# Layer 1 row selection: all one-hot pick matrices built on one engine, with a single ready counter

A Trainium2 kernel in raw Bass, reviewed for correctness before it was run.

## The reference

~~~python
import numpy as np
import jax
import jax.numpy as jnp
def _softmax(x, axis=-1):
    return jax.nn.softmax(x, axis=axis)
def _gelu(x):
    return jax.nn.gelu(x, approximate=True)
def _silu(x):
    return jax.nn.silu(x)
def _sigmoid(x):
    return jax.nn.sigmoid(x)
def _layernorm(x, axis=-1, eps=1e-05):
    m = jnp.mean(x, axis=axis, keepdims=True)
    v = jnp.var(x, axis=axis, keepdims=True)
    return (x - m) / jnp.sqrt(v + eps)
def _scatter_add(tgt, idx, src, axis=0):
    return tgt.at[idx].add(src)
def _segment_sum(src, seg, n):
    return jax.ops.segment_sum(src, seg, n)
kernel_name = 'mk_gnn_preln_d2_gnn_r8_14eea4'
def setup_inputs(seed: int=0):
    np.random.seed(seed)
    _w = jnp.asarray
    def _rec_inputs():
        import jax
        import jax.numpy as jnp
        _gk = jax.random.key(seed)
        x = -0.0005121 + 1.001 * jax.random.normal(jax.random.fold_in(_gk, 1), (12500, 32), jnp.float32)
        src = jax.random.randint(jax.random.fold_in(_gk, 2), (400000,), 0, 12500, jnp.int32)
        dst = jax.random.randint(jax.random.fold_in(_gk, 3), (400000,), 0, 12500, jnp.int32)
        _o = jnp.argsort(dst, stable=True)
        src = src[_o]
        dst = dst[_o]
        edge_attr_32 = 0.000216709 + 1.00012 * jax.random.normal(jax.random.fold_in(_gk, 11), (400000, 32), jnp.float32)
        edge_attr_4 = 0.000714719 + 1.00021 * jax.random.normal(jax.random.fold_in(_gk, 12), (400000, 4), jnp.float32)
        edge_weight = 0.000452788 + 0.999756 * jax.random.normal(jax.random.fold_in(_gk, 14), (400000,), jnp.float32)
        return (x, src, dst, edge_attr_32, edge_attr_4, edge_weight)
    x, src, dst, edge_attr_32, edge_attr_4, edge_weight = _rec_inputs()
    def _L0_gnn_setup():
        import jax, jax.numpy as jnp
        import numpy as np
        N_NODES = 12500
        N_EDGES = 200000
        D_FEAT = 32
        key = jax.random.key(seed)
        k1, k2, k3 = jax.random.split(key, 3)
        x = jax.random.normal(k1, (N_NODES, D_FEAT), dtype=jnp.float32)
        a = jax.random.randint(k2, (2, N_EDGES), 0, N_NODES, dtype=jnp.int64)
        e = jax.random.normal(k3, (N_EDGES,), dtype=jnp.float32)
        return {'x': x, 'a': a, 'e': e}
    _L0_gnn_all = _L0_gnn_setup()
    _L0_gnn_in = {k: v for k, v in _L0_gnn_all.items() if k in ()}
    del _L0_gnn_all
    def _L1_gnn_setup():
        import jax, jax.numpy as jnp
        import numpy as np
        MUL = 8
        N_NODES = 12500
        N_EDGES = 100000
        EDGE_DIM = 32
        MLP_DIM = 64
        W_NUMEL = 4 * MUL * MUL
        ALPHA = 0.25
        C110 = 1.0 / np.sqrt(3.0)
        SI_SCALE = 1.0 / np.sqrt(MUL)
        key = jax.random.key(seed)
        ks = jax.random.split(key, 10)
        node_attr = jax.random.normal(ks[0], (N_NODES, 4 * MUL), dtype=jnp.float32)
        edge_index = jax.random.randint(ks[1], (2, N_EDGES), 0, N_NODES, dtype=jnp.int64)
        edge_sh = jax.random.normal(ks[2], (N_EDGES, 4), dtype=jnp.float32)
        edge_feat = jax.random.normal(ks[3], (N_EDGES, EDGE_DIM), dtype=jnp.float32)
        W1 = jax.random.normal(ks[4], (EDGE_DIM, MLP_DIM), dtype=jnp.float32) / np.sqrt(EDGE_DIM)
        b1 = jnp.zeros((MLP_DIM,), dtype=jnp.float32)
        W2 = jax.random.normal(ks[5], (MLP_DIM, W_NUMEL), dtype=jnp.float32) / np.sqrt(MLP_DIM)
        b2 = jnp.zeros((W_NUMEL,), dtype=jnp.float32)
        si_w0 = jax.random.normal(ks[6], (MUL, MUL), dtype=jnp.float32)
        si_w1 = jax.random.normal(ks[7], (MUL, MUL), dtype=jnp.float32)
        return {'node_attr': node_attr, 'edge_index': edge_index, 'edge_sh': edge_sh, 'edge_feat': edge_feat, 'W1': W1, 'b1': b1, 'W2': W2, 'b2': b2, 'si_w0': si_w0, 'si_w1': si_w1}
    _L1_gnn_all = _L1_gnn_setup()
    _L1_gnn_in = {k: v for k, v in _L1_gnn_all.items() if k in ('W1', 'b1', 'W2', 'b2', 'si_w0', 'si_w1')}
    del _L1_gnn_all
    return {'x': x, 'src': src, 'dst': dst, 'edge_attr_32': edge_attr_32, 'edge_attr_4': edge_attr_4, 'edge_weight': edge_weight, 'L1_gnn_W1': _L1_gnn_in['W1'], 'L1_gnn_b1': _L1_gnn_in['b1'], 'L1_gnn_W2': _L1_gnn_in['W2'], 'L1_gnn_b2': _L1_gnn_in['b2'], 'L1_gnn_si_w0': _L1_gnn_in['si_w0'], 'L1_gnn_si_w1': _L1_gnn_in['si_w1']}
def reference(x, src, dst, edge_attr_32, edge_attr_4, edge_weight, L1_gnn_W1, L1_gnn_b1, L1_gnn_W2, L1_gnn_b2, L1_gnn_si_w0, L1_gnn_si_w1):
    import jax
    import jax.numpy as jnp
    def _L0_gnn_ref(x, a, e):
        import jax, jax.numpy as jnp
        import numpy as np
        N_NODES = 12500
        N_EDGES = 200000
        D_FEAT = 32
        src = a[0]
        tgt = a[1]
        msgs = x[src] * e[:, None]
        out = jax.ops.segment_sum(msgs, tgt, num_segments=x.shape[0])
        return out
    def _L1_gnn_ref(node_attr, edge_index, edge_sh, edge_feat, W1, b1, W2, b2, si_w0, si_w1):
        import jax, jax.numpy as jnp
        import numpy as np
        MUL = 8
        N_NODES = 12500
        N_EDGES = 100000
        EDGE_DIM = 32
        MLP_DIM = 64
        W_NUMEL = 4 * MUL * MUL
        ALPHA = 0.25
        C110 = 1.0 / np.sqrt(3.0)
        SI_SCALE = 1.0 / np.sqrt(MUL)
        n = node_attr.shape[0]
        e = edge_sh.shape[0]
        h = jax.nn.relu(edge_feat @ W1 + b1)
        w = (h @ W2 + b2).reshape(e, 4, MUL, MUL)
        w_000, w_011, w_101, w_110 = (w[:, 0], w[:, 1], w[:, 2], w[:, 3])
        s = node_attr[:, :MUL]
        v = node_attr[:, MUL:].reshape(n, MUL, 3)
        src, dst = (edge_index[0], edge_index[1])
        s_e = s[src]
        v_e = v[src]
        sh0 = edge_sh[:, 0]
        sh1 = edge_sh[:, 1:4]
        m0 = ALPHA * (jnp.einsum('ei,eio->eo', s_e * sh0[:, None], w_000) + C110 * jnp.einsum('eim,em,eio->eo', v_e, sh1, w_110))
        m1 = ALPHA * (jnp.einsum('ei,em,eio->eom', s_e, sh1, w_011) + jnp.einsum('eim,eio->eom', v_e * sh0[:, None, None], w_101))
        out0 = jax.ops.segment_sum(m0, dst, num_segments=n)
        out1 = jax.ops.segment_sum(m1.reshape(e, MUL * 3), dst, num_segments=n).reshape(n, MUL, 3)
        out0 = out0 + SI_SCALE * (s @ si_w0)
        out1 = out1 + SI_SCALE * jnp.einsum('nim,io->nom', v, si_w1)
        return jnp.concatenate([out0, out1.reshape(n, MUL * 3)], axis=-1)
    edge_index = jnp.stack([src, dst])
    h = jnp.maximum(_layernorm(x, axis=-1), 0.0)
    x = x + _L0_gnn_ref(h, edge_index, edge_weight)
    h = jnp.maximum(_layernorm(x, axis=-1), 0.0)
    x = x + _L1_gnn_ref(h, edge_index, edge_attr_4, edge_attr_32, L1_gnn_W1, L1_gnn_b1, L1_gnn_W2, L1_gnn_b2, L1_gnn_si_w0, L1_gnn_si_w1)
    return x
_drawn_inputs = setup_inputs
def setup_inputs(seed=0):
    import zlib
    import numpy as np
    out = dict(_drawn_inputs(seed))
    spreads = {'L1_gnn_b1': (0.0, 0.1), 'L1_gnn_b2': (0.0, 0.1)}
    factors = {}
    for name, (base, spread) in spreads.items():
        noise = np.random.default_rng([zlib.crc32(name.encode()), seed]).standard_normal(out[name].shape)
        drawn = base * np.exp(spread * noise) if base else spread * noise
        out[name] = jnp.asarray(drawn.astype(out[name].dtype))
    for name, factor in factors.items():
        out[name] = (out[name] * factor).astype(out[name].dtype)
    return out
~~~

## The kernel before

This version passed the check below.

Parts that the change does not touch are left out, as marked.

~~~python
from contextlib import ExitStack
import concourse.bass as bass
from concourse import mybir
P = 128
G = 6
SUP = G * P
HALF = SUP // 2
WIN = 32
R0 = 6
R1 = 6
MUL = 8
D = 4 * MUL
HID = 64
BLK = MUL * MUL
WN = 4 * BLK
PC = 5 * MUL
VEC = 2 * MUL
TILE = MUL * PC + 3 * MUL
C110 = 3 ** -0.5
PEG = 3
PERIOD = 3
EXTRA = 2
SLOTS = PERIOD + EXTRA
BATCH = PERIOD
RING1 = 3
GB = 7
GT = G - 1
PAIR = 2
JG = 4
EPS = 1e-5
# ... lines 31 to 34 left out
ALU = mybir.AluOpType
ACT = mybir.ActivationFunctionType
AX = mybir.AxisListType.X
def largest_divisor(n, most):
    return max(k for k in range(1, most + 1) if n % k == 0)
def gnn_two_layers(nc, x, src_t, src_pe, src_last, dst_flat, dst_t, ew_t, ft_sh, sh_one, w1_2, b1_2, w2_2, si_mat, iota,
                   rows, ident, stacked, b2_2, marks, out):
    N = x.shape[0]
    T = src_t.shape[1]
    S = T // G
    NP = largest_divisor(N, 125)
    J = N // NP
    GR = J // JG
    GU = largest_divisor(GR, 5)
    CH = GR // GU
    SPP = largest_divisor(S, 125)
    SK = S // SPP
    NPE = src_pe.shape[0]
    KP = largest_divisor(NPE, P)
    KK = NPE // KP
    NWIN = -(-N // WIN)
    AW = NWIN * WIN + WIN
    NC = -(-N // (GB * P))
    KD = NC * GB * D
    DIV_BITS, DIV_BY = 10, 147
    assert NC * D <= 512 and GB == 7
    assert all((k * DIV_BY) >> DIV_BITS == k // GB for k in range(-(-N // P)))
    assert TILE + WIN + GB <= 384 and J % JG == 0 and S // R0 >= 2 and GU >= 2 and J * D - NC * D >= R1 // 2 * (HALF + 2 * G * 4) + 2 * HALF + 2 * G * MUL * 5 + G * WIN
    assert AW % 2 == 0 and R0 % PERIOD == 0 and NPE == S + EXTRA * (S // PERIOD) and S % R0 == 0 and S % R1 == 0
    def gathered_by_pool(r):
        return GT - 1 if r % PERIOD < EXTRA else GT
    def first_pick(b, r):
        return b * (R0 // PERIOD * SLOTS) + r // PERIOD * SLOTS + 2 * (r % PERIOD) - SLOTS
    def picks_of(r):
        return G - gathered_by_pool(r)
    def extra_row(b, r):
        return b * (R0 // PERIOD * EXTRA) + r // PERIOD * EXTRA + r % PERIOD
    def nth(b, r):
        return (b - 1) * R1 + r
    def pick_by_act(r):
        return r % 2 == 1
    def pick_turn(b, r):
        return (b - 1) * (R1 // 2) + r // 2 + 1
    def whole_by_pool(s):
        return s is not None and s < PERIOD
    def arrivals0(b, r):
        return 16 * (b * gathered_by_pool(r) + (G if r < PERIOD else gathered_by_pool(r)))
    def keys0(b, r):
        return b * 32 + (32 if r >= PERIOD else 0)
    def arrivals(b, r):
        return 16 * (G + b * GT)
    def before(b, r, ring, k):
        return b + (r - k) // ring, (r - k) % ring
    with ExitStack() as ctx:
        def sb(name, shape, dt=F32):
            return ctx.enter_context(nc.sbuf_tensor(name, shape, dt))
        def psum(name, shape):
            return ctx.enter_context(nc.psum_tensor(name, shape, F32))
        def sem(name):
            return ctx.enter_context(nc.semaphore(name))
        def sems(name, ring):
            return [sem(f"{name}{r}") for r in range(ring)]
        h0_dram = nc.dram_tensor("h0_table", [N, D], F32).ap()
        h1_dram = nc.dram_tensor("h1_table", [N, D], F32).ap()
        base_dram = nc.dram_tensor("base_table", [S], I32).ap()
        key_dram = nc.dram_tensor("key_table", [NPE, 1, P], F32).ap()
        span_dram = nc.dram_tensor("span_table", [S], I32).ap()
# ... lines 102 to 182 left out
        picked_ps = hp_ps[:, 0:NC * D]
        key1 = feat
        group1_hot = sb("group1_hot", [P, NC])
        group1_prod = squares[:, 0:NC * D].rearrange("p (d c) -> p d c", d=D)
        group_hot, group_of = sb("group_hot", [P, NC]), sb("group_of", [P, NPE])
        x_in = sems("x_in", CH)
        dst_in, dstt_in, iota_in, const_in, part_in = (
            sem(n) for n in ("dst_in", "dstt_in", "iota_in", "const_in", "part_in"))
        key_cut, key_out, consts_ready = sem("key_cut"), sem("key_out"), sem("consts_ready")
        groups_cut = sem("groups_cut")
        reduced, table_ready, tab_out, tab_in, rel_ready = (
            sem(n) for n in ("reduced", "table_ready", "tab_out", "tab_in", "rel_ready"))
        cleared, ones_set = sem("cleared"), sem("ones_set")
        w2_scaled, bias_step, bias_ready = sem("w2_scaled"), sem("bias_step"), sem("bias_ready")
        norm_step, squared, rectified = (sems(n, CH) for n in ("norm_step", "squared", "rectified"))
        var_ready, std_ready, h_ready, h_out = (sem(n) for n in ("var_ready", "std_ready", "h_ready", "h_out"))
        act_staged, pool_staged, folded, added = ([sem(f"{n}{layer}") for layer in (0, 1)] for n in (
            "act_staged", "pool_staged", "folded", "added"))
        res_out, dve_staged = sem("res_out"), sem("dve_staged")
        by_pool, by_act = ((2, 3), (3,)), ((0, 1), (0,))
        si_scaled, feat_staged, turned, turned_copied, si_done, si_added = (
            sem(n) for n in ("si_scaled", "feat_staged", "turned", "turned_copied", "si_done", "si_added"))
        idx0_ready, z0_in = (sems(n, R0) for n in ("idx0_ready", "z0_in"))
        idx_in, ew_in = ([sem(f"{n}{part}") for part in ("first", "rest")] for n in ("idx_in_", "ew_in_"))
        msg0_ready, sum0_ready, acc0_done = sem("msg0_ready"), sem("sum0_ready"), sem("acc0_done")
        keys_in = sems("keys_in", R0 // BATCH)
        table_padded, split_act, split_dve = (sem(n) for n in ("table_padded", "split_act", "split_dve"))
        table_in = sems("table_in", 2)
        pick_ready, picked, group_step, selected = (
            sem(n) for n in ("pick_ready", "picked", "group_step", "selected"))
        keys1_in = sems("keys1_in", R1 // BATCH)
        table1_in, split1_act, split1_dve = sem("table1_in"), sem("split1_act"), sem("split1_dve")
        pick1_by_dve, pick1_by_act, rows_off, picked1, group1_step, selected1 = (
            sem(n) for n in ("pick1_by_dve", "pick1_by_act", "rows_off", "picked1", "group1_step", "selected1"))
        idx1_ready, z1_in = (sems(n, R1) for n in ("idx1_ready", "z1_in"))
        ft_in = sems("ft_in", R1 // 2)
        hidpre_ready, hid_ready, wts_ready, wts_used = (
            sem(n) for n in ("hidpre_ready", "hid_ready", "wts_ready", "wts_used"))
        last_wts_used, half_ready, bias_put = sem("last_wts_used"), sem("half_ready"), sem("bias_put")
        scalars_ready, coef_ready, hot1_ready, near_ready = (
            sem(n) for n in ("scalars_ready", "coef_ready", "hot1_ready", "near_ready"))
        prod_step, msg1_ready, sum1_ready, sum1_reduced, sum1_folded, acc1_done = (
            sem(n) for n in ("prod_step", "msg1_ready", "sum1_ready", "sum1_reduced", "sum1_folded", "acc1_done"))
        def supertiles(eng, ring, body, lag=0, written_out=0):
            full = S // ring - written_out
            for s in range(ring):
                body(0, s, s)
            with eng.Fori(1, full) as b:
                for r in range(ring):
# ... lines 232 to 234 left out
        def groups(eng, body):
            for k in range(GU):
                body(k, k, True, 0)
            if GR > GU:
                with eng.Fori(1, GR // GU) as g:
                    for k in range(GU):
                        body(g * GU + k, k, False, g)
        assert JG * D == P and G == 6 and 4 * WN == 1024 and R1 == 2 * BATCH == 2 * RING1 and SLOTS >= RING1
        def stage_chunk(op, c, js, staged):
            for j in js:
# ... lines 245 to 258 left out
        NR = len(in_rows(NP))
# ... lines 260 to 264 left out
        def _(sp):
# ... lines 266 to 303 left out
            def load_keys(b, r, s):
# ... lines 305 to 308 left out
                sp.dma_start(key[:, r:r + count, :],
                             key_dram[bass.ds(n, count)].rearrange("s a e -> a s e").to_broadcast([P, count, P])
                             ).then_inc(keys_in[r // BATCH], 16)
                if count == BATCH:
                    extra = R0 + extra_row(0, r)
                    sp.dma_start(key[:, extra:extra + EXTRA, :],
                                 key_dram[bass.ds(extra_row(b, r) + S, EXTRA)].rearrange("s a e -> a s e")
                                 .to_broadcast([P, EXTRA, P])).then_inc(keys_in[r // BATCH], 16)
            def load0(b, r, s):
                if s == 0:
# ... lines 319 to 343 left out
            def load1(b, r, s):
                n = b * R1 + r
                if r % 2 == 0:
                    if s is None or s >= R1:
                        sp.wait_ge(hidpre_ready, n - R1 + 2)
                        sp.nop(nofuse=True)
                        sp.wait_ge(msg1_ready, n - R1 + 2)
                        sp.nop(nofuse=True)
                    pair = s // 2 if s is not None else b * (R1 // 2) + r // 2
                    sp.dma_start(ft_sh_sb[:, r // 2, :], ft_sh[pair]).then_inc(ft_in[r // 2], 16)
                if r >= R1 - 2 and (s is None or s - r + R1 < S):
                    at = 0 if r == R1 - 2 else BATCH
                    if s == R1 - 2:
                        sp.wait_ge(turned, GR)
                        sp.wait_ge(h_out, 32 * CH * NR)
                        load_blocks(h1_dram, 0, N // P).then_inc(table1_in, 16)
                        if N % P:
                            load_last_block(h1_dram).then_inc(table1_in, 16)
                    if s is None or s >= R1:
                        for t in (at + 1, at + 2):
                            sp.wait_ge(pick1_by_act if pick_by_act(t) else pick1_by_dve, pick_turn(b, t))
                            sp.nop(nofuse=True)
                    sp.dma_start(key1[:, at:at + BATCH, :], key_dram[bass.ds(n - r + R1 + at, BATCH)].rearrange("s a e -> a s e")
                                 .to_broadcast([P, BATCH, P])).then_inc(keys1_in[at // BATCH], 16)
            supertiles(sp, R1, load1, written_out=1)
            wide_loads(1, [(ft_sh_sb[0:2 * D, 0, 0:HALF], ft_sh[:, :, 0:HALF].rearrange("s (q k) e -> (s q) k e", q=2)),
                           (ft_sh_sb[:, 0, HALF:HALF + G * 4], sh_one)])
            for c in range(CH):
                cols = slice(c * GU * JG * D, (c + 1) * GU * JG * D)
                sp.wait_ge(added[1], c + 1)
                for lot in in_rows(NP):
                    sp.dma_start(out.rearrange("(p j) d -> p (j d)", p=NP)[lot, cols], x_sb[lot, cols]).then_inc(res_out, 16)
            sp.wait_ge(res_out, 16 * CH * NR)
        @block.gpsimd
        def _(pool):
            pool.memset(one_sb[:], 1.0).then_inc(ones_set, 1)
            pool.memset(ones_sb[:], 1.0).then_inc(ones_set, 1)
            def gathers(ring, rows, idx_ready, z_in, used, tiles_of):
                def gather(b, r, s):
                    n = b * ring + r
                    pool.wait_ge(idx_ready[r], b + 1)
                    if s is None or s >= ring:
                        pool.nop(nofuse=True)
                        pool.wait_ge(used, n - ring + 1)
                    pool.nop(nofuse=True)
                    for u in range(tiles_of(r, s)):
                        pool.indirect_dma_start(
# ... lines 391 to 393 left out
            def scale_chunk(turn, c):
                pool.wait_ge(rectified[c], turn + 1)
                pool.nop(nofuse=True)
                pool.wait_ge(norm_step[c], turn * 5 + 5)
                pool.nop(nofuse=True)
                pool.tensor_tensor(chunk_columns(big, c), chunk_columns(big, c),
                                   chunk_stats(st_inv, c).unsqueeze(2).to_broadcast([NP, J // CH, D]), ALU.mult
# ... lines 401 to 441 left out
        def _(act):
# ... lines 443 to 446 left out
            def square(turn, c):
                act.wait_ge(norm_step[c], turn * 5 + 3)
                nc.scalar.activation(chunk_columns(squares, c), chunk_columns(big, c), ACT.Square).then_inc(squared[c], 1)
                act.wait_ge(squared[c], turn + 1)
                nc.scalar.activation(chunk_columns(big, c), chunk_columns(big, c), ACT.Relu).then_inc(rectified[c], 1)
            def copy_indices(n, r, ready):
                nc.scalar.activation(idx[:, r, :], idx_all[:, bass.ds(n * G, G)], ACT.Copy).then_inc(ready[r], 1)
            def clear(cols):
                nc.scalar.activation(acc[:, cols], one_sb[0:D].to_broadcast([D, AW // 2]), ACT.Copy, scale=0.0).then_inc(cleared, 1)
            act.wait_ge(ones_set, 2)
            clear(slice(0, AW // 2))
# ... lines 458 to 477 left out
            nc.scalar.activation(iota_ps, iota_sb[:], ACT.Copy).then_inc(consts_ready, 1)
            nc.scalar.activation(rows_ps, rows_sb[:], ACT.Copy).then_inc(consts_ready, 1)
            act.wait_ge(table_ready, 2)
            nc.scalar.dma_start(base_dram.rearrange("(p k) -> p k", p=SPP), least_i[:]).then_inc(tab_out, 16)
# ... lines 482 to 485 left out
            act.wait_ge(tab_out, 32)
            nc.scalar.dma_start(base_bc[:], base_dram.rearrange("(a s) -> a s", a=1).to_broadcast([P, S])).then_inc(tab_in, 16)
            nc.scalar.dma_start(base_row[:], base_dram.rearrange("(a s) -> a s", a=1)).then_inc(tab_in, 16)
            nc.scalar.dma_start(span_row, span_dram.rearrange("(a s) -> a s", a=1)).then_inc(tab_in, 16)
            clear(slice(AW // 2, AW))
            act.wait_ge(const_in, 16 * 8)
            nc.scalar.activation(si_sb[:], si_raw, ACT.Copy, scale=MUL ** -0.5).then_inc(si_scaled, 1)
            for t, n in ((w2_sb[:], MUL), (b2_sb, 2 * MUL)):
                cols = t.rearrange("p (i c) -> p i c", i=n)[:, :, 0:MUL]
                nc.scalar.activation(cols, cols, ACT.Copy, scale=C110).then_inc(w2_scaled, 1)
            def weigh(b, r, s):
                n = b * R0 + r
# ... lines 498 to 530 left out
            def stage_feat(n, k, first, g):
                if k == 0:
                    act.wait_ge(h_ready, g + CH + 1)
                    if not first:
                        act.nop(nofuse=True)
                if not first:
                    act.wait_ge(turned, n - GU + 1)
                    act.nop(nofuse=True)
                nc.scalar.activation(feat[0:NP, k], big[0:NP, bass.ds(n * JG * D, JG * D)], ACT.Copy
                                     ).then_inc(feat_staged, 1)
# ... lines 541 to 544 left out
            def si_copies(n, k, first, g):
                stage_feat(n, k, first, g)
                if not first or k >= 1:
                    copy_turned(n - 1, (k - 1) % GU)
            groups(act, si_copies)
            copy_turned(GR - 1, GU - 1)
            def relu_hidden(q):
                return nc.scalar.activation(hid[:, q], hidden_ps, ACT.Relu, bias=b1_sb[:])
            def scale_rows(n, r, q):
                nc.scalar.activation(scalars[:, q], z[:, r].rearrange("p g (i c) -> p g i c", c=4)[:, :, :, 0], ACT.Copy
                                     ).then_inc(scalars_ready, 1)
                for u in range(G):
                    last = nc.scalar.activation(coef[:, q, u, :, 1:5], z[:, r, u, :].rearrange("p (i c) -> p i c", c=4),
                                                ACT.Copy, scale=sh_of(r)[:, u, 0:1])
                last.then_inc(coef_ready, 1)
            def rows_away(b, t, s):
                act.wait_ge(keys1_in[t // BATCH], b * 16)
                if s is None or s + 4 >= R1 + RING1:
                    act.wait_ge(picked1, nth(b, t) - RING1 + 1)
                off = pick[:, t % RING1]
                for blk in range(GB):
                    last = nc.scalar.activation(off[:, blk, :], key1[:, t], ACT.Abs, scale=-1.0, bias=rows_sb[:, blk:blk + 1])
                last.then_inc(rows_off, 1)
                act.wait_ge(rows_off, pick_turn(b, t))
                nc.scalar.activation(off, off.bitcast(F32), ACT.Relu, scale=-1.0, bias=one_sb[:]).then_inc(pick1_by_act, 1)
            def edge_rows(b, r, s):
                n = b * R1 + r
                def prepare(m, bv, v, t):
                    act.wait_ge(hidpre_ready, m + 1)
                    if t is None or t >= 2:
                        act.wait_ge(wts_ready, m - 1)
                    relu_hidden(v % 2).then_inc(hid_ready, 1)
                    act.wait_ge(z1_in[v], arrivals(bv, v))
                    act.wait_ge(ft_in[v // 2], (bv + 1) * 16)
                    if t is None or t >= 2:
                        act.wait_ge(wts_used, m - 1)
                    if t is None or t >= R1:
                        act.wait_ge(selected1, nth(bv, v) + 1)
                    scale_rows(m, v, v % 2)
                    if t is None or t >= 1:
                        act.wait_ge(hot1_ready, m)
                    for u in range(G):
                        last = nc.scalar.activation(near[:, u, :], iota_sb[:], ACT.Abs, scale=-1.0,
                                                    bias=rel_sb[:, bass.ds(m * G + u, 1)])
                    last.then_inc(near_ready, 1)
                    act.wait_ge(near_ready, m + 1)
                    if t is None or t >= R1:
                        act.wait_ge(sum1_ready, m - R1 + 1)
                    nc.scalar.activation(onehot[:, v], near, ACT.Relu, scale=-1.0, bias=one_sb[:]
                                         ).then_inc(hot1_ready, 1)
                if s == 0:
                    prepare(0, 0, 0, 0)
                if s is None or s + 1 < S:
                    prepare(n + 1, *before(b, r, R1, -1), None if s is None else s + 1)
                if s is None or s + R1 < S:
                    copy_indices(n + R1, r, idx1_ready)
                bt, t = before(b, r, R1, -4)
                if pick_by_act(t) and (s is None or R1 <= s + 4 < S):
                    rows_away(bt, t, s)
                if s == 1:
                    act.wait_ge(table1_in, 16 * (1 + (N % P > 0)))
                    for half in table_halves:
                        nc.scalar.activation(parts_flat[:, 0, half], table[:, half], ACT.Copy).then_inc(split1_act, 1)
            supertiles(act, R1, edge_rows, written_out=1)
            act.wait_ge(acc1_done, S)
            with if_wide(act):
                with act.Fori(0, S) as n:
                    act.wait_ge(hidpre_ready, n + S + 1)
                    act.nop(nofuse=True)
                    relu_hidden(0).then_inc(hid_ready, 1)
                    act.wait_ge(wide_z[1], (n + 1) * 16 * G)
                    act.nop(nofuse=True)
                    act.wait_ge(wide_in[1], (n + 1) * 48)
                    act.nop(nofuse=True)
                    scale_rows(n + S, 0, 0)
                act.wait_ge(wide_free[1], S + 1)
            for c in range(CH):
                if c >= 2:
                    act.wait_ge(folded[1], (c - 1) * GU)
                    act.nop(nofuse=True)
                stage_chunk(copy_column, c, by_act[1], act_staged[1])
        @block.tensor
        def _(pe):
# ... lines 628 to 652 left out
            supertiles(pe, R0, sum0, lag=4)
            def wide_sums(layer, before, sums):
                with if_wide(pe):
                    with pe.Fori(0, S) as n:
# ... lines 657 to 701 left out
            def weight_bank(q, k):
                return w_ps[:, 0, 2, :] if k == 2 else w_ps[:, q, k, :]
            def bias(q, k, rows):
                return pe.matmul(weight_bank(q, k), ones_sb[rows, :], b2_rows[rows, :], start=True, stop=False)
            def tile_weights(q, k, place, rows, column, stop):
# ... lines 707 to 736 left out
            def edge_layer(b, r, s):
# ... lines 738 to 744 left out
                if s is None or s < S:
                    if s is None or s >= 1:
                        pe.wait_ge(last_wts_used, n)
                    bias(q, 2, halves[q])
                    if s is None or s >= 2:
                        pe.wait_ge(wts_used, n - 1)
                    bias(q, 1 - q, halves[q]).then_inc(bias_put, 1)
                    if s is None or s + 1 < S:
                        if r % 2:
                            pe.wait_ge(ft_in[(r + 1) % R1 // 2], (b + (r + 1) // R1 + 1) * 16)
                        pe.wait_ge(hid_ready, n + 1)
                        hidden((r + 1) % R1).then_inc(hidpre_ready, 1)
                    bias(q, q, halves[q])
                    pe.wait_ge(hid_ready, n + 1)
                    weights(n, q, q).then_inc(wts_ready, 1)
                bt, t = before(b, r, R1, -2)
                if s is None or R1 <= s + 2 < S:
                    i = nth(bt, t)
                    if s == R1 - 2:
                        pe.wait_ge(split1_dve, 2)
                    pe.wait_ge(pick1_by_act if pick_by_act(t) else pick1_by_dve, pick_turn(bt, t))
                    if s is None or s + 2 > R1:
                        pe.wait_ge(group1_step, i * 2)
                    for blk in range(GB):
                        for p in range(2):
                            mm = pe.matmul(picked_ps, pick[:, t % RING1, blk, :], parts[:, p, :, blk, :],
                                           start=(blk == 0 and p == 0), stop=(blk == GB - 1 and p == 1))
                    mm.then_inc(picked1, 1)
                if s is None or s >= 3:
                    pe.wait_ge(sum1_reduced, n - 2)
                    if s is None or s >= 4:
                        pe.wait_ge(acc1_done, n - 3)
                    fold_sums((r - 3) % 2).then_inc(sum1_folded, 1)
                if s is None or 2 <= s <= S + 1:
                    v = (r - 2) % R1
                    pe.wait_ge(msg1_ready, n - 1)
# ... lines 781 to 783 left out
            def wide_weights(n):
                pe.wait_ge(wide_in[1], (n + 1) * 48)
                pe.nop(nofuse=True)
                hidden(0).then_inc(hidpre_ready, 1)
                pe.wait_ge(hid_ready, n + S + 1)
                pe.nop(nofuse=True)
                bias(0, 0, halves[0])
                bias(0, 2, halves[0])
                bias(0, 1, halves[1]).then_inc(bias_put, 1)
                weights(n + S, 0, 0).then_inc(wts_ready, 1)
            def wide_sums1(turn):
                window_sums(0, 0).then_inc(wide_partial, 1)
                pe.wait_ge(wide_reduced, turn + 1)
                pe.nop(nofuse=True)
                return fold_sums(0)
            wide_sums(1, wide_weights, wide_sums1)
            folds(1)
        @block.vector
        def _(dve):
            per = J // CH
            def centre(of, turn, c, ready, at):
                dve.wait_ge(ready, at)
                nc.vector.tensor_reduce(chunk_stats(st_sum, c), chunk_columns(of, c), AX, ALU.add).then_inc(norm_step[c], 1)
                dve.wait_ge(norm_step[c], turn * 5 + 1)
# ... lines 808 to 842 left out
            group_number(key_group, key_part, key_cut, 0)
            nc.vector.scalar_tensor_tensor(key_low, key_group, -float(GB * P), key_part, ALU.mult, ALU.add).then_inc(key_cut, 1)
            dve.wait_ge(dst_in, 16 * len(in_rows(SPP)))
            dst_s = dst_sb.rearrange("p (k e) -> p k e", k=SK)
# ... lines 847 to 883 left out
            def take_sums(n, s, base, done, total_ps):
                if s is None or s >= 1:
                    dve.wait_ge(done, n)
                at = acc[:, bass.ds(base, WIN)]
                nc.vector.tensor_tensor(at, at, total_ps, ALU.add).then_inc(done, 1)
            def make_picks(b, r, s):
                whole = s is None or s - r % BATCH + BATCH <= S
                dve.wait_ge(keys_in[r // BATCH], keys0(b, r) - (0 if whole else 16))
                for e in range(picks_of(r)):
                    i, k = first_pick(b, r) + e, (first_pick(0, r) + e) % SLOTS
                    if s is None or s >= 2 * PERIOD:
                        dve.wait_ge(picked, i - SLOTS + 1)
                    nc.vector.tensor_tensor(pick[:, k], rows_ps.unsqueeze(2).to_broadcast([P, GB, P]),
                                            key[:, R0 + extra_row(0, r) if e else r].unsqueeze(1).to_broadcast([P, GB, P]),
                                            ALU.is_equal).then_inc(pick_ready, 1)
            def select_group(b, r, e):
                i, k = first_pick(b, r) + e, (first_pick(0, r) + e) % SLOTS
                of = extra_row(b, r) + S if e else b * R0 + r
                done = i * 2
                nc.vector.tensor_tensor(group_hot[:], iota_ps[:, 0:NC], group_of[:, bass.ds(of, 1)].to_broadcast([P, NC]),
                                        ALU.is_equal).then_inc(group_step, 1)
                dve.wait_ge(picked, i + 1)
                dve.wait_ge(group_step, done + 1)
# ... lines 907 to 946 left out
            supertiles(dve, R0, layer0, lag=6, written_out=1)
            def wide_supertiles(layer, before, last_add, total_ps, between=lambda turn: None):
                free, stepped, hot, summed = wide_free[layer], wide_step[layer], wide_hot[layer], wide_sum[layer]
                added = wide_added[layer]
                with if_wide(dve):
# ... lines 952 to 954 left out
                    with dve.Fori(0, S) as n:
# ... lines 956 to 967 left out
                        with dve.Fori(0, NWIN) as w:
                            turn = n * NWIN + w
                            nc.vector.tensor_tensor(
                                onehot[:, 0], iota_sb[:].unsqueeze(1).to_broadcast([P, G, WIN]),
                                wide_dst[:].unsqueeze(2).to_broadcast([P, G, WIN]), ALU.is_equal).then_inc(hot, 1)
                            between(turn)
                            dve.wait_ge(summed, turn + 1)
# ... lines 975 to 977 left out
                            at = acc[:, bass.ds(w * WIN, WIN)]
                            nc.vector.tensor_tensor(at, at, total_ps, ALU.add).then_inc(added, 1)
                            dve.wait_ge(added, turn * 2 + 2)
                            dve.nop(nofuse=True)
# ... lines 982 to 1009 left out
            STEPS = 4
# ... lines 1011 to 1014 left out
            def products(n, r, q, v, place, mark, select, reduce):
# ... lines 1016 to 1035 left out
                def vector_rows(wts, tiles):
                    e = slice(tiles.start * MUL, tiles.stop * MUL)
                    shape = [P, tiles.stop - tiles.start, MUL, 3, MUL]
                    nc.vector.tensor_tensor(
                        vector_out[:, tiles],
                        wts[:, :, 3 * MUL:4 * MUL].rearrange("p (g i) o -> p g i o", i=MUL).unsqueeze(3).to_broadcast(shape),
                        cf[:, e, 2:5].rearrange("p (g i) m -> p g i m", i=MUL).unsqueeze(4).to_broadcast(shape), ALU.mult)
                def scalar_rows(wts, tiles):
                    e = slice(tiles.start * MUL, tiles.stop * MUL)
                    shape = [P, tiles.stop - tiles.start, MUL, 2, MUL]
                    return nc.vector.tensor_tensor(
                        scalar_out[:, tiles],
                        wts[:, :, 0:2 * MUL].rearrange("p (g i) (b o) -> p g i b o", i=MUL, b=2),
                        cf[:, e, 0:2].rearrange("p (g i) b -> p g i b", i=MUL).unsqueeze(4).to_broadcast(shape), ALU.mult)
                first_tiles, last_tiles = slice(0, G - PAIR), slice(G - PAIR, G)
                scalar_products(last_wts_ps, last_tiles)
                dve.wait_ge(coef_ready, n + 1)
                vector_rows(last_wts_ps, last_tiles)
                step(2)
                scalar_rows(last_wts_ps, last_tiles).then_inc(last_wts_used, 1)
                scalar_products(wts_ps[q], first_tiles).then_inc(prod_step, 1)
                vector_rows(wts_ps[q], first_tiles)
                place()
                scalar_rows(wts_ps[q], first_tiles).then_inc(wts_used, 1)
                step(3)
                nc.vector.tensor_reduce(t011[:], p011[:], AX, ALU.add
                                        ).then_inc(prod_step, 1)
                select()
                reduce()
                step(4)
                nc.vector.tensor_tensor(last_out, t011[:].unsqueeze(2).to_broadcast([P, G, 3, MUL]),
                                        sh1.unsqueeze(3).to_broadcast([P, G, 3, MUL]), ALU.mult).then_inc(msg1_ready, 1)
            def make_pick1(b, r, s):
                bt, t = before(b, r, R1, -4)
                dve.wait_ge(keys1_in[t // BATCH], bt * 16)
                if s is None or s + 4 >= R1 + RING1:
                    dve.wait_ge(picked1, nth(bt, t) - RING1 + 1)
                nc.vector.tensor_tensor(pick[:, t % RING1], rows_ps.unsqueeze(2).to_broadcast([P, GB, P]),
                                        key1[:, t].unsqueeze(1).to_broadcast([P, GB, P]), ALU.is_equal
                                        ).then_inc(pick1_by_dve, 1)
            def mark_group1(n):
                nc.vector.tensor_tensor(group1_hot[:], iota_sb[:, 0:NC], group_of[:, bass.ds(n + 2, 1)].to_broadcast([P, NC]),
                                        ALU.is_equal).then_inc(group1_step, 1)
            def select_group1(b, r):
                bt, v = before(b, r, R1, -2)
                i = nth(bt, v)
                dve.wait_ge(picked1, i + 1)
                dve.wait_ge(group1_step, i * 2 + 1)
                by_group = picked_ps.rearrange("p (c d) -> p d c", d=D)
                nc.vector.tensor_tensor(group1_prod, by_group, group1_hot[:].unsqueeze(1).to_broadcast([P, D, NC]), ALU.mult
                                        ).then_inc(group1_step, 1)
            def sum_groups1(b, r):
                bt, v = before(b, r, R1, -2)
                dve.wait_ge(group1_step, nth(bt, v) * 2 + 2)
                nc.vector.tensor_reduce(z[:, v, GT, :], group1_prod, AX, ALU.add
                                        ).then_inc(selected1, 1)
            def layer1(b, r, s):
                n = b * R1 + r
# ... lines 1094 to 1097 left out
                        base.append(first_column(n - 3))
                selects = s is None or R1 <= s + 2 < S
                def mark():
                    if selects:
                        mark_group1(n)
                def select():
                    if selects:
                        select_group1(b, r)
                def reduce():
                    if s is None or s >= 3:
                        dve.wait_ge(sum1_folded, n - 2)
                    if s is None or 2 <= s <= S + 1:
                        dve.wait_ge(sum1_ready, n - 1)
                    if s is None or s >= 3:
                        take_sums(n - 3, None if s is None else s - 3, base[0], acc1_done, total1_ps)
                    if not pick_by_act((r + 4) % R1) and (s is None or R1 <= s + 4 < S):
                        make_pick1(b, r, s)
                    if s is None or 2 <= s <= S + 1:
                        reduce_sums(q).then_inc(sum1_reduced, 1)
                    if selects:
                        sum_groups1(b, r)
                if s == 2:
                    split_table(split1_act, split1_dve)
                if s is None or s < S:
                    products(n, r, q, r % 3, place, mark, select, reduce)
                else:
                    place()
                    reduce()
            supertiles(dve, R1, layer1, lag=3, written_out=1)
            def wide_messages1(n):
                dve.wait_ge(wide_in[1], (n + 1) * 48)
                products(n + S, 0, 0, 0, lambda: None, lambda: None, lambda: None, lambda: None)
            def wide_reduce(turn):
                dve.wait_ge(wide_partial, turn + 1)
                dve.nop(nofuse=True)
                reduce_sums(0).then_inc(wide_reduced, 1)
            wide_supertiles(1, wide_messages1, acc1_done, total1_ps, wide_reduce)
# ... lines 1135 to 1145 left out
def kernel(**inputs):
# ... lines 1147 to 1150 left out
    N, E = a["x"].shape[0], a["src"].shape[0]
    S = -(-E // (SUP * R1)) * R1
# ... lines 1153 to 1166 left out
    w2_2 = np.tile(by_input(a["L1_gnn_W2"]), (2, 1))
    b2_2 = np.tile(by_input(a["L1_gnn_b2"]), (P, 2))
# ... lines 1169 to 1175 left out
    stacked = np.tile(alpha * np.eye(WIN, dtype=np.float32), (P // WIN, 1))
# ... lines 1177 to 1186 left out
    arrays = {
# ... lines 1188 to 1196 left out
        "iota": np.tile(np.arange(WIN, dtype=np.float32), (P, 1)),
# ... lines 1198 to 1203 left out
    for name, v in arrays.items():
        v = np.ascontiguousarray(v)
        sent[f"in_{name}"] = v
        args.append(nc.dram_tensor(f"in_{name}", v.shape, mybir.dt.from_np(v.dtype), kind="ExternalInput").ap())
    args.append(nc.dram_tensor("out_0", (N, D), F32, kind="ExternalOutput").ap())
# ... lines 1209 to 1212 left out
~~~

## The change

In layer 1, the sixth edge tile of each supertile from the second block on is fetched by a one-hot matmul against an on-chip table instead of a gather. The one-hot matrices were built alternately by the Vector engine (`is_equal`) and the Scalar engine (`Abs`, then `Relu(1 - d)`). This version builds every one on the Scalar engine with `rows_away` and drops `make_pick1`, which takes a wide compare off the busy Vector engine. The two parity-split counters become one, `pick1_ready`, which rises by one per supertile and is indexed with `nth`.

~~~diff
--- before.py
+++ after.py
@@ -70,12 +70,8 @@
     def extra_row(b, r):
         return b * (R0 // PERIOD * EXTRA) + r // PERIOD * EXTRA + r % PERIOD
     def nth(b, r):
         return (b - 1) * R1 + r
-    def pick_by_act(r):
-        return r % 2 == 1
-    def pick_turn(b, r):
-        return (b - 1) * (R1 // 2) + r // 2 + 1
     def whole_by_pool(s):
         return s is not None and s < PERIOD
     def arrivals0(b, r):
         return 16 * (b * gathered_by_pool(r) + (G if r < PERIOD else gathered_by_pool(r)))
@@ -211,10 +207,10 @@
         pick_ready, picked, group_step, selected = (
             sem(n) for n in ("pick_ready", "picked", "group_step", "selected"))
         keys1_in = sems("keys1_in", R1 // BATCH)
         table1_in, split1_act, split1_dve = sem("table1_in"), sem("split1_act"), sem("split1_dve")
-        pick1_by_dve, pick1_by_act, rows_off, picked1, group1_step, selected1 = (
-            sem(n) for n in ("pick1_by_dve", "pick1_by_act", "rows_off", "picked1", "group1_step", "selected1"))
+        pick1_ready, rows_off, picked1, group1_step, selected1 = (
+            sem(n) for n in ("pick1_ready", "rows_off", "picked1", "group1_step", "selected1"))
         idx1_ready, z1_in = (sems(n, R1) for n in ("idx1_ready", "z1_in"))
         ft_in = sems("ft_in", R1 // 2)
         hidpre_ready, hid_ready, wts_ready, wts_used = (
             sem(n) for n in ("hidpre_ready", "hid_ready", "wts_ready", "wts_used"))
@@ -359,11 +355,10 @@
                         load_blocks(h1_dram, 0, N // P).then_inc(table1_in, 16)
                         if N % P:
                             load_last_block(h1_dram).then_inc(table1_in, 16)
                     if s is None or s >= R1:
-                        for t in (at + 1, at + 2):
-                            sp.wait_ge(pick1_by_act if pick_by_act(t) else pick1_by_dve, pick_turn(b, t))
-                            sp.nop(nofuse=True)
+                        sp.wait_ge(pick1_ready, nth(b, at + 2) + 1)
+                        sp.nop(nofuse=True)
                     sp.dma_start(key1[:, at:at + BATCH, :], key_dram[bass.ds(n - r + R1 + at, BATCH)].rearrange("s a e -> a s e")
                                  .to_broadcast([P, BATCH, P])).then_inc(keys1_in[at // BATCH], 16)
             supertiles(sp, R1, load1, written_out=1)
             wide_loads(1, [(ft_sh_sb[0:2 * D, 0, 0:HALF], ft_sh[:, :, 0:HALF].rearrange("s (q k) e -> (s q) k e", q=2)),
@@ -564,10 +559,10 @@
                 off = pick[:, t % RING1]
                 for blk in range(GB):
                     last = nc.scalar.activation(off[:, blk, :], key1[:, t], ACT.Abs, scale=-1.0, bias=rows_sb[:, blk:blk + 1])
                 last.then_inc(rows_off, 1)
-                act.wait_ge(rows_off, pick_turn(b, t))
-                nc.scalar.activation(off, off.bitcast(F32), ACT.Relu, scale=-1.0, bias=one_sb[:]).then_inc(pick1_by_act, 1)
+                act.wait_ge(rows_off, nth(b, t) + 1)
+                nc.scalar.activation(off, off.bitcast(F32), ACT.Relu, scale=-1.0, bias=one_sb[:]).then_inc(pick1_ready, 1)
             def edge_rows(b, r, s):
                 n = b * R1 + r
                 def prepare(m, bv, v, t):
                     act.wait_ge(hidpre_ready, m + 1)
@@ -598,9 +593,9 @@
                     prepare(n + 1, *before(b, r, R1, -1), None if s is None else s + 1)
                 if s is None or s + R1 < S:
                     copy_indices(n + R1, r, idx1_ready)
                 bt, t = before(b, r, R1, -4)
-                if pick_by_act(t) and (s is None or R1 <= s + 4 < S):
+                if s is None or R1 <= s + 4 < S:
                     rows_away(bt, t, s)
                 if s == 1:
                     act.wait_ge(table1_in, 16 * (1 + (N % P > 0)))
                     for half in table_halves:
@@ -761,9 +756,9 @@
                 if s is None or R1 <= s + 2 < S:
                     i = nth(bt, t)
                     if s == R1 - 2:
                         pe.wait_ge(split1_dve, 2)
-                    pe.wait_ge(pick1_by_act if pick_by_act(t) else pick1_by_dve, pick_turn(bt, t))
+                    pe.wait_ge(pick1_ready, i + 1)
                     if s is None or s + 2 > R1:
                         pe.wait_ge(group1_step, i * 2)
                     for blk in range(GB):
                         for p in range(2):
@@ -1064,16 +1059,8 @@
                 reduce()
                 step(4)
                 nc.vector.tensor_tensor(last_out, t011[:].unsqueeze(2).to_broadcast([P, G, 3, MUL]),
                                         sh1.unsqueeze(3).to_broadcast([P, G, 3, MUL]), ALU.mult).then_inc(msg1_ready, 1)
-            def make_pick1(b, r, s):
-                bt, t = before(b, r, R1, -4)
-                dve.wait_ge(keys1_in[t // BATCH], bt * 16)
-                if s is None or s + 4 >= R1 + RING1:
-                    dve.wait_ge(picked1, nth(bt, t) - RING1 + 1)
-                nc.vector.tensor_tensor(pick[:, t % RING1], rows_ps.unsqueeze(2).to_broadcast([P, GB, P]),
-                                        key1[:, t].unsqueeze(1).to_broadcast([P, GB, P]), ALU.is_equal
-                                        ).then_inc(pick1_by_dve, 1)
             def mark_group1(n):
                 nc.vector.tensor_tensor(group1_hot[:], iota_sb[:, 0:NC], group_of[:, bass.ds(n + 2, 1)].to_broadcast([P, NC]),
                                         ALU.is_equal).then_inc(group1_step, 1)
             def select_group1(b, r):
@@ -1109,10 +1096,8 @@
                     if s is None or 2 <= s <= S + 1:
                         dve.wait_ge(sum1_ready, n - 1)
                     if s is None or s >= 3:
                         take_sums(n - 3, None if s is None else s - 3, base[0], acc1_done, total1_ps)
-                    if not pick_by_act((r + 4) % R1) and (s is None or R1 <= s + 4 < S):
-                        make_pick1(b, r, s)
                     if s is None or 2 <= s <= S + 1:
                         reduce_sums(q).then_inc(sum1_reduced, 1)
                     if selects:
                         sum_groups1(b, r)
~~~

## The check

The check is the build for the chip, then a run in the instruction-level simulator with its race detector on. The run must end, and the outputs must be finite and agree with the reference within bounds. The ways it can end:

A. it passes
B. a data race: two accesses to the same memory (SBUF, PSUM or DRAM) that nothing orders, a PSUM bank conflict among them
C. a semaphore race: a wait that different increments can meet, or an increment or clear that is not ordered with a wait and can change what the wait sees
D. deadlock or hang: instructions wait on each other for ever, whether the build finds the cycle, the simulator stops, or the run times out
E. NaN or inf turns up in an output or on the way
F. wrong values: finite, but they differ from the reference by more than the check allows
G. a read of memory that was never written or still holds another tile's data, or an access out of bounds
H. the build refuses the kernel: no space, an operand or instruction that the hardware rules do not allow, or a check of the builder such as low-precision accumulation
I. the chip stops the program with an error

## The review, before the run

**Counts of `pick1_ready` and `rows_off`.** ACT at step s handles supertile s+4, under `if s is None or R1 <= s + 4 < S`. With `before(b, r, R1, -4)`, s=2 gives bt=1, t=0, `nth`=0; s=3 gives 1; s=8 gives 6. The index runs without gaps through the first block, the `Fori` and the written-out last block, and ends at S-7. Each call adds one to `rows_off` and one to `pick1_ready`. So `act.wait_ge(rows_off, nth(b, t) + 1)` and PE's `pe.wait_ge(pick1_ready, i + 1)` name exactly the increment they need. Only ACT increments either counter, in order.

**Ring of three pick slots.** ACT writes `pick[:, t % RING1]`. From `s + 4 >= R1 + RING1`, i.e. `nth` >= 3, it first waits `picked1 >= nth - 2`, which is PE finished with the matrix three before. R1=6 is a multiple of 3, so slots stay consistent across blocks. The in-place `Relu` reads after the `rows_off` wait.

**First writes of slots 0, 1, 2 (s=2, 3, 4).** Layer 0 leaves DVE writes and PE reads on these slots. ACT has waited on `h_ready` for layer 1 in `stage_feat`. That lies behind layer 0's fold and add, so those accesses are ordered. Slot 1 was already first written by ACT.

**`key1` reuse.** SP reloads `key1[:, at:at + BATCH]` after `sp.wait_ge(pick1_ready, nth(b, at + 2) + 1)`. For at=0 that is 6(b-1)+3, and for at=3 it is 6(b-1)+6: all three readers of that half are done. Those readers also contain all three waits on `keys1_in[at // BATCH]`, so the next DMA increment cannot overtake a pending wait. The first loads still wait for `turned`, which frees `feat`.

**Deadlock.**
- PE step s needs the pick made at ACT step s-2. PE already waits `hid_ready >= s+1`, which ACT raises at step s-1, so the pick wait adds no new edge.
- ACT step s needs `picked1 >= s-4`. `prepare(s+1)` has already waited `selected1 >= s-4`, which implies it.
- SP at (b, 4) needs a pick from ACT step 6b-2, and at (b, 5) one from step 6b+1. The loaded keys are first wanted at steps 6b+2 and 6b+5. No cycle.
- At s=2 ACT waits for the first key load, which SP issues at its step 4 with no wait on later ACT work.

**Ordering lost with `make_pick1`.**
- PE used to learn of DVE step s-2 through the DVE pick counter. It still waits `last_wts_used >= n`, raised in DVE step s-1, which is stronger.
- DVE's dropped `picked1` wait is weaker than `select_group1`'s `picked1 >= i+1`.
- In `reduce()`, odd steps already ran `take_sums` straight into `reduce_sums`, so that sequence is proven.

**PSUM.** The new path reads `rows_sb`, `key1` and `one_sb` in SBUF. DVE's layer-1 reads of `rows_ps` disappear. `picked_ps` keeps its `group1_step` guard.

**Numerics.** Keys and rows are small integers, so `relu(1 - |row - key|)` is exactly 1 or 0. Odd tiles already used this form.

**Build.** One semaphore fewer. Operand shapes and dtypes are those already used for odd tiles. No shown use of `pick_by_act`, `pick_turn` or the old counters is left. The ACT loop holds more register-valued waits, of a form it already had.

**Least trust.** ACT's pick write at s=2 is one step earlier than any ACT pick write before, and it is not ordered against DVE's `split_table` at step 2 (ACT has only `wts_used >= 2`). That would race only if `table` shared bytes with `pick`, and the allocation lines are omitted. `big[0:NP, ...]` suggests `big` has 128 partitions and could host the 3136-column table in its 3200 columns. The table load's wait on `turned` and `h_out` is also just what frees `big`. Sharing with `pick` therefore looks unlikely.

Chances: A 88%, B 5%, C 1%, D 2%, E 0.5%, F 1%, G 0.5%, H 1.5%, I 0.5%.

Forecast: A

## The result

The version passed the check. It also gave the right result on a Trainium2 chip.

## Why

**Indices.** The ACT step for supertile n calls `rows_away` for supertile n+4, so `nth(bt, t)` equals n-2. Step 2 gives index 0, step 5 gives 3, and the first trip of the `Fori` (b=1, r=0) gives 4. The guard `s is None or R1 <= s + 4 < S` ends the sequence at index S-7. Each call adds one to `rows_off` and one to `pick1_ready`, and only ACT raises either. The wait before the `Relu` and PE's `pe.wait_ge(pick1_ready, i + 1)` therefore name exactly their own increment.

Leaving `pick_turn` in the `rows_off` wait would have broken this. At b=1, t=1 it gives 1, while the call needs 2. The `Relu` could then read differences that had not landed (not run).

**Key rows.** Each half of `key1` has three readers, all on ACT. SP reloads a half only after `sp.wait_ge(pick1_ready, nth(b, at + 2) + 1)`. This counts the third reader's `Relu`, which itself waited for the seven `Abs` reads. The same three calls hold all the waits on `keys1_in[at // BATCH]`, so its next increment cannot overtake a pending wait. Without the `+ 1`, the new keys could land under the third reader (not run).

**Pick slots.** From index 3 on, ACT first waits for `picked1 >= nth - 2`, so PE has finished with the matrix three earlier in the same slot. R1 = 6 is a multiple of RING1 = 3, so slots stay aligned across blocks.

The first three writes have no such wait. At step 2, however, `prepare(3)` has already waited for `wts_ready >= 2` and `wts_used >= 2`. PE and DVE are then both past layer 0, where they used these slots.

**Deadlock.**
- In PE's code for step n, `pe.wait_ge(hid_ready, n + 1)` stands before the pick wait. ACT raises that count in step n-1, and it builds index n-4 in step n-2. PE's pick wait is thus for something ACT does earlier in its own order.
- In ACT's step s, `prepare(s + 1)` stands before `rows_away` and waits for `selected1 >= s - 4`. DVE raises that only after `picked1 >= s - 4`, so ACT's wait on `picked1` adds nothing.
- SP issues the first key load in its step 4, right after the table load. ACT already waits for that table load at step 1.

**What DVE's removed work used to order.** PE keeps `pe.wait_ge(last_wts_used, n)`, raised in DVE step n-1. That is later than the pick counter's DVE step n-2. DVE keeps `dve.wait_ge(picked1, i + 1)` in `select_group1`, which asks for n-3 where `make_pick1` asked for n-4. Odd steps of the earlier version already ran `take_sums` followed directly by `reduce_sums`.

**Numbers.** Keys and row numbers are whole numbers, so `Relu(1 - |row - key|)` is exactly 1 or 0. The earlier version, which passed, used this form for odd tiles.

**What is not settled by the text.** Slot 0 is now written by ACT at step 2, where the latest layer-1 work of DVE that ACT's printed waits cover is `wts_used >= 2`, raised in DVE step 1. Nothing shown orders that write against `split_table`, which DVE runs at the start of its step 2. At step 3, `wts_used >= 3` does provide that order. Unless a left-out line orders the two, the write is safe only if slot 0 of `pick` shares no bytes with those that `split_table` touches. The lines that place the buffers, and the body of `split_table`, are left out. The clean race detector implies that they do not conflict, but does not show the layout. No run shown says whether the change is faster.

## On a chip

A simulator pass shows that no check fired in that run; it is not a run on a chip. The Trainium skill's page "VectorE: DVE Perf Modes" reports that on trn2 a Vector instruction can read stale data that the instruction before it on the same engine has just written when no semaphore lies between, and reports the same for a ScalarE accumulator output read as the next instruction's scale. The in-place `Abs` then `Relu` on ScalarE is a read after write on one engine too, and the `rows_off` wait in the code orders it. This version also gave the right result on a Trainium2 chip; how many runs that covers is not shown.

## The review in hindsight

The forecast was right. The deciding step was writing every wait as a step number: "The index runs without gaps", then "`prepare(s+1)` has already waited `selected1 >= s-4`, which implies it". That closed both the wrong-count and the deadlock suspicions with lines of code. Asking what the removed `make_pick1` had ordered for PE and DVE was the other necessary step.

One argument was weaker than it needed to be. For the first writes of the slots, the review relied on `h_ready`: "That lies behind layer 0's fold and add". The line that raises `h_ready` is not printed. The printed waits in `prepare(3)`, `wts_ready >= 2` and `wts_used >= 2`, prove the same thing directly. The review cited the second of them only under "Least trust".

The place it trusted least, the write at step 2 beside `split_table`, is a real pair with no order between them in the shown code. Giving it 5% for B and calling shared bytes unlikely matched the result.

## What to carry to other kernels

When work moves from two engines to one and two counters become one, rewrite every wait as an absolute count and check it against the increment it is meant to name, including the reload of the source buffer. Then list what the removed instructions ordered for other engines, and find for each a remaining wait that is at least as strong. Check also the first write of each slot by its new engine, since that write may come earlier than any it made before and lack an order the old engine had for free.
